# A change to a kernel

A Trainium2 kernel in Tile for eight cores. Each change is traced through the code before it is run; then its result is given, and at the end why.

## The inputs

From the reference program:

~~~python
kernel_name = 'mk_xattn_ffn_d1_seqx_r8_073fe8'
~~~

The reference program's inputs, by name, type and shape, before any split over the cores:

~~~text
x: bfloat16 [8, 128, 256]
ctx_512: bfloat16 [8, 128, 64]
L0_xattn_Wq: bfloat16 [256, 256]
L0_xattn_Wkv_expand: bfloat16 [512, 64]
L0_xattn_Wout: bfloat16 [256, 256]
L0_ffn_gate_weight: bfloat16 [8, 256]
L0_ffn_gate_lora_A: bfloat16 [16, 256]
L0_ffn_gate_lora_B: bfloat16 [8, 16]
L0_ffn_gate_up_proj: bfloat16 [8, 256, 256]
L0_ffn_down_proj: bfloat16 [8, 128, 256]
L0_ffn_gup_lora_A: bfloat16 [8, 16, 256]
L0_ffn_gup_lora_B: bfloat16 [8, 256, 16]
L0_ffn_down_lora_A: bfloat16 [8, 16, 128]
L0_ffn_down_lora_B: bfloat16 [8, 256, 16]
~~~

## The kernel

This version passes the check below.

~~~python
import math
from contextlib import ExitStack
import concourse.tile as tile
from concourse import mybir
from concourse.libnrt import (
    PhysicalAddress,
    get_dma_mask_from_physical,
    logical_to_physical_core_id,
)
BF = mybir.dt.bfloat16
F32 = mybir.dt.float32
U32 = mybir.dt.uint32
ALU = mybir.AluOpType
ACTF = mybir.ActivationFunctionType
AX = mybir.AxisListType
NEG = -1.0e30
EPS_HI = 207.0 / 4096.0
def input_shard_spec():
    ax = ("core_a", "core_b", "hbm")
    return {"x": (ax, None, None), "ctx_512": (ax, None, None)}
def kernel(tc, ins, outs):
    nc = tc.nc
    out = outs[0]
    V, S, G, T = nc.vector, nc.scalar, nc.gpsimd, nc.tensor
    with ExitStack() as stack:
        sb = stack.enter_context(tc.sbuf_pool(name="sb", bufs=1))
        ps = stack.enter_context(tc.psum_pool(name="ps", bufs=1))
        def st(shape, dt=BF, name=None):
            return sb.tile(shape, dt, name=name, tag=name)
        def bank(name, tag, dt=F32):
            return ps.tile([128, 512 if dt == F32 else 1024], dt, name=name, tag=tag)
        def mm(o, l, r, start=False):
            T.matmul(o, lhsT=l, rhs=r, start=start, stop=True, skip_group_check=True)
        def evac(eng, o, i):
            if eng is S:
                S.copy(o, i)
            else:
                eng.tensor_copy(o, i)
        x_sb = st([128, 256], name="x_sb")
        ctx_sb = st([128, 64], name="ctx_sb")
        wq_sb = st([128, 2, 256], name="wq_sb")
        wkv_sb = st([128, 4, 64], name="wkv_sb")
        wout_sb = st([128, 2, 256], name="wout_sb")
        gw_sb = st([8, 256], name="gw_sb")
        gA_sb = st([16, 256], name="gA_sb")
        gBT_sb = st([16, 8], name="gBT_sb")
        gup_sb = st([128, 2, 8, 256], name="gup_sb")
        down_sb = st([128, 8, 256], name="down_sb")
        uA_sb = st([128, 256], name="uA_sb")
        uB_sb = st([128, 2, 8, 16], name="uB_sb")
        dA_sb = st([128, 128], name="dA_sb")
        dB_sb = st([128, 2, 8, 16], name="dB_sb")
        mine = st([128, 256], name="mine")
        every = st([128, 7, 256], name="every")
        ident = st([128, 128], name="ident")
        maskS = st([128, 128], name="maskS")
        maskT = st([128, 128], name="maskT")
        cmat = st([128, 2, 256], name="cmat")
        o256 = st([128, 128], name="o256")
        msk = st([128, 2], F32, name="msk")
        msk2 = st([128, 2], F32, name="msk2")
        iota8 = st([128, 2, 8], F32, name="iota8")
        mhalf = st([128, 1], F32, name="mhalf")
        epc = st([128, 2], name="epc")
        eps = st([128, 1], F32, name="eps")
        vE = st([128, 16, 17], name="vE")
        dAp = st([128, 1152], name="dAp")
        ENG = mybir.EngineType
        with tc.manual_schedule():
            def ld(o, i, slow=False):
                nc.sync.dma_start(out=o, in_=i, allow_slow_non_contiguous=slow)
            ld(x_sb[:], ins["x"][0])
            ld(wkv_sb[:].rearrange("p c l -> p (c l)"), ins["L0_xattn_Wkv_expand"][:, :].rearrange("(p c) l -> p (c l)", p=128))
            ld(wq_sb[:], ins["L0_xattn_Wq"][:, :].rearrange("(c p) h -> p c h", p=128))
            ld(ctx_sb[:], ins["ctx_512"][0])
            ld(wout_sb[:], ins["L0_xattn_Wout"][:, :].rearrange("(c p) h -> p c h", p=128))
            ld(uA_sb[:], ins["L0_ffn_gup_lora_A"][:, :, :].rearrange("e r h -> (e r) h"))
            ld(dA_sb[:], ins["L0_ffn_down_lora_A"][:, :, :].rearrange("e r i -> (e r) i"))
            for c in range(2):
                ld(uB_sb[:, c], ins["L0_ffn_gup_lora_B"][:, c * 128:(c + 1) * 128, :].rearrange("e p r -> p e r"), slow=True)
            for c in range(2):
                ld(dB_sb[:, c], ins["L0_ffn_down_lora_B"][:, c * 128:(c + 1) * 128, :].rearrange("e p r -> p e r"), slow=True)
            ld(down_sb[:, 6:8], ins["L0_ffn_down_proj"][6:8].rearrange("e i h -> i e h"))
            for hc in range(2):
                ld(gup_sb[:, hc], ins["L0_ffn_gate_up_proj"][:, hc * 128:(hc + 1) * 128, :].rearrange("e p o -> p e o"))
            ld(down_sb[:, 0:6], ins["L0_ffn_down_proj"][0:6].rearrange("e i h -> i e h"))
            S.preload_act_table_set("natural_log_exp_and_others")
            wz = st([128, 128], name="wz")
            V.memset(wz[:], 0.0)
            V.memset(ident[:], 1.0)
            V.memset(maskS[:], 0.0)
            V.memset(maskT[:], 0.0)
            G.affine_select(out=ident[:], in_=ident[:], pattern=[[-1, 128]], compare_op=ALU.is_equal, fill=0.0, base=0, channel_multiplier=1)
            G.affine_select(out=maskS[:], in_=maskS[:], pattern=[[-1, 128]], compare_op=ALU.is_ge, fill=NEG, base=0, channel_multiplier=1)
            G.affine_select(out=maskT[:], in_=maskT[:], pattern=[[1, 128]], compare_op=ALU.is_ge, fill=NEG, base=0, channel_multiplier=-1)
            V.memset(eps[:], 1e-5)
            V.memset(mhalf[:], -0.5)
            V.memset(epc[:, 0:1], EPS_HI)
            V.memset(epc[:, 1:2], 16.0 * math.sqrt(1e-5) - EPS_HI)
            V.memset(vE[:, :, 16:17], 1.0)
            V.memset(o256[:], 1.0 / 256.0)
            for e2 in range(2):
                V.tensor_reduce(out=msk[:, e2:e2 + 1], in_=ident[:].rearrange("p (b e d) -> p e b d", e=2, d=16)[:, e2], axis=AX.XY, op=ALU.add)
            V.memset(cmat[:], -1.0 / 256.0)
            V.tensor_scalar_mul(msk2[:], msk[:], 2.0)
            G.dma_start(out=gw_sb[:], in_=ins["L0_ffn_gate_weight"][:, :])
            G.dma_start(out=gA_sb[:], in_=ins["L0_ffn_gate_lora_A"][:, :])
            G.dma_start(out=gBT_sb[:], in_=ins["L0_ffn_gate_lora_B"][:, :].rearrange("e r -> r e"), allow_slow_non_contiguous=True)
            G.iota(iota8[:], pattern=[[0, 2], [1, 8]], base=0, channel_multiplier=0, allow_small_or_imprecise_dtypes=True)
            G.affine_select(out=cmat[:], in_=cmat[:], pattern=[[128, 2], [-1, 256]], compare_op=ALU.not_equal, fill=255.0 / 256.0, base=0, channel_multiplier=1)
            G.memset(every[:].bitcast(F32), 0.0)
            G.memset(dAp[:].bitcast(F32), 0.0)
            gB2 = st([16, 8], name="gB2")
            G.tensor_scalar(out=gB2[:], in0=gBT_sb[:], scalar1=2.0, scalar2=None, op0=ALU.mult)
            cstack = ExitStack()
            cc = cstack.enter_context(tc.collective(replica_groups=[list(range(8))], shared_outs=[every[:]], sems=1))
            bc4 = lambda t: t[:].unsqueeze(1).to_broadcast([128, 4, 128])
            pS, pT = {}, {}
            def warm(o, n):
                for _ in range(n):
                    mm(o, ident[:], ident[:], start=True)
            for j in range(3):
                pS[j] = bank(f"pS{j}", f"s{j}")
                mm(pS[j][:], ident[:], bc4(maskS), start=True)
            pw = bank("p_warm", "m0")
            warm(pw[:, 0:128], 2)
            bs1 = st([128, 6], F32, name="bs1")
            mv1 = st([128, 2], F32, name="mv1")
            lv1 = st([128, 1], F32, name="lv1")
            rs1 = st([128, 1], F32, name="rs1")
            nmean = st([128, 1], name="nmean")
            xc = st([128, 256], name="xc")
            pmean = st([128, 1], name="pmean")
            ctxT = st([64, 128], name="ctxT")
            WkT = st([64, 256], name="WkT")
            WvT = st([64, 256], name="WvT")
            WqT = st([128, 2, 256], name="WqT")
            xn = st([128, 256], name="xn")
            xnT = st([128, 256], name="xnT")
            V.bn_stats(out=bs1[:], in_=x_sb[:])
            V.bn_aggr(out=mv1[:], in_=bs1[:])
            S.activation(out=lv1[:], in_=mv1[:, 1:2], func=ACTF.Ln, bias=eps[:])
            S.activation(out=rs1[:], in_=lv1[:], func=ACTF.Exp, scale=-0.5)
            V.tensor_scalar_mul(nmean[:], mv1[:, 0:1], -1.0)
            V.tensor_scalar(out=xc[:], in0=x_sb[:], scalar1=mv1[:, 0:1], scalar2=None, op0=ALU.subtract)
            p_kv = bank("p_kv", "m1", BF)
            for c in range(4):
                T.transpose(p_kv[0:64, c * 128:128 + c * 128], wkv_sb[:, c], ident[:])
            wv = p_kv[0:64, 0:512].rearrange("p (c n) -> p n c", c=4)
            for a in range(2):
                evac(S, WkT[:, a * 128:(a + 1) * 128].rearrange("q (r n c) -> q r n c", r=4, n=8, c=4), wv[:, 0:64].rearrange("q (r a n) c -> q a r n c", r=4, a=2)[:, a])
            V.tensor_scalar(out=xn[:], in0=x_sb[:], scalar1=mv1[:, 0:1], scalar2=rs1[:], op0=ALU.subtract, op1=ALU.mult)
            V.tensor_scalar_mul(pmean[:], nmean[:], -1.0)
            p_wq = [bank("p_wq0", "t1", BF), bank("p_wq1", "s3", BF)]
            p_x = bank("p_x", "t0", BF)
            def wqT(hc):
                for oc in range(2):
                    T.transpose(p_wq[hc][:, oc * 128:(oc + 1) * 128], wq_sb[:, oc, hc * 128:(hc + 1) * 128], ident[:])
            T.transpose(p_wq[0][0:64, 512:640], ctx_sb[:], ident[:])
            wqT(0)
            wqT(1)
            for hc in range(2):
                T.transpose(p_x[:, hc * 128:(hc + 1) * 128], xn[:, hc * 128:(hc + 1) * 128], ident[:])
            for hc in range(2):
                T.transpose(p_kv[:, 512 + hc * 128:640 + hc * 128], uA_sb[:, hc * 128:(hc + 1) * 128], ident[:])
            for hc in range(2):
                evac((V, S)[hc], WqT[:, hc].rearrange("p (a r x) -> p a r x", a=2, r=4), p_wq[hc][:, 0:256].rearrange("p (r a x) -> p a r x", r=4, a=2))
            evac(V, ctxT[:], p_wq[0][0:64, 512:640])
            evac(V, xnT[:], p_x[:, 0:256])
            pk = [bank("p_k0", "m0"), bank("p_k1", "s3")]
            for a in range(2):
                mm(pk[a][:, 0:128], WkT[:, a * 128:(a + 1) * 128], ctxT[:], start=True)
            kM = st([128, 2, 2, 128], name="kM")
            for e2 in range(2):
                S.activation(out=kM[:, 0, e2], in_=pk[0][:, 0:128], func=ACTF.Copy, scale=msk[:, e2:e2 + 1])
            V.tensor_tensor(out=kM[:, 1], in0=pk[1][:, 0:128].unsqueeze(1).to_broadcast([128, 2, 128]), in1=msk[:].unsqueeze(2).to_broadcast([128, 2, 128]), op=ALU.mult)
            pq = [bank("p_q0", "t0"), bank("p_q1", "t1")]
            for a in range(2):
                for hc in range(2):
                    mm(pq[a][:, 0:128], WqT[:, hc, a * 128:(a + 1) * 128], xnT[:, hc * 128:(hc + 1) * 128], start=(hc == 0))
            qT = st([128, 2, 128], name="qT")
            for a in range(2):
                evac((S, V)[a], qT[:, a], pq[a][:, 0:128])
            gF = st([128, 2, 8], F32, name="gF")
            gC = st([128, 2, 8], F32, name="gC")
            ghl = st([128, 2, 2, 8], name="ghl")
            gT = st([128, 2, 2, 9], name="gT")
            G.memset(gT[:, 0, :, 8:9], 1.0 / 256.0)
            Wg2 = st([128, 2, 9], name="Wg2")
            p_g0 = p_kv[:].bitcast(F32)[:, 400:416]
            for hc in range(2):
                mm(p_g0[:, hc * 8:hc * 8 + 8], gw_sb[:, hc * 128:(hc + 1) * 128], ident[0:8, 0:8], start=(hc == 0))
                mm(p_g0[:, hc * 8:hc * 8 + 8], gA_sb[:, hc * 128:(hc + 1) * 128], gB2[:])
            T.transpose(p_kv[:, 864:992], dA_sb[:], ident[:])
            evac(V, gF[:].rearrange("p a e -> p (a e)"), p_g0)
            uAT = st([128, 2, 128], name="uAT")
            evac(V, uAT[:].rearrange("p a b -> p (a b)"), p_kv[:, 512:768])
            V.tensor_copy(dAp[:].rearrange("p (e x) -> p e x", x=144)[:, :, 0:16], p_kv[:, 864:992].rearrange("p (e r) -> p e r", r=16))
            evac(G, ghl[:, 0], gF[:])
            G.tensor_tensor(out=ghl[:, 1], in0=gF[:], in1=ghl[:, 0], op=ALU.subtract)
            evac(S, WvT[:].rearrange("q (n c) -> q n c", c=4), wv[:, 64:128])
            def t_mask(j, tag):
                pT[j] = bank(f"pT{j}", tag)
                mm(pT[j][:], ident[:], bc4(maskT), start=True)
            pS[3] = bank("pS3", "s3")
            mm(pS[3][:], ident[:], bc4(maskS), start=True)
            for a in range(2):
                for j in range(4):
                    mm(pS[j][:, a * 256:(a + 1) * 256], qT[32 * j:32 * j + 32, a], kM[32 * j:32 * j + 32, a].rearrange("p e k -> p (e k)"))
            negm = st([128, 4, 4], name="negm")
            pj = {}
            def red(j):
                V.tensor_reduce(out=negm[:, j], in_=pS[j][:].rearrange("p (c k) -> p c k", c=4), axis=AX.X, op=ALU.max, negate=True)
            def madd_exp(j):
                for c in range(4):
                    mm(pT[j][:, c * 128:(c + 1) * 128], negm[:, j, c:c + 1].to_broadcast([128, 128]), ident[:])
                pj[j] = st([128, 4, 128], name=f"P{j}")
                S.activation(out=pj[j][:].rearrange("p c k -> p (c k)"), in_=pT[j][:], func=ACTF.Exp, scale=0.25)
            oN = st([128, 16, 16], name="oN")
            rcp = st([128, 16], F32, name="rcp")
            pO = {}
            def pvmm(j):
                if j % 2 == 0:
                    pO[j // 2] = bank(f"pO{j // 2}", ("m0", "t1")[j // 2])
                for c in range(4):
                    h = 4 * (j % 2) + c
                    mm(pO[j // 2][:, h * 17:(h + 1) * 17], pj[j][:, c], vE[:, 4 * j + c], start=(h == 0))
            def norm(i):
                pOv = pO[i][:, 0:136].rearrange("p (h d) -> p h d", d=17)
                V.reciprocal(rcp[:, 8 * i:8 * i + 8], pOv[:, :, 16])
                V.tensor_tensor(out=oN[:, 8 * i:8 * i + 8], in0=pOv[:, :, 0:16], in1=rcp[:, 8 * i:8 * i + 8].unsqueeze(2).to_broadcast([128, 8, 16]), op=ALU.mult)
            red(0)
            red(1)
            for j, t in ((0, "m0"), (1, "t1"), (2, "t0"), (3, "m1")):
                t_mask(j, t)
            for a in range(2):
                for e2 in range(2):
                    for j in range(4):
                        c = a * 2 + e2
                        mm(pT[j][:, c * 128:(c + 1) * 128], kM[32 * j:32 * j + 32, a, e2], qT[32 * j:32 * j + 32, a])
            p_v = bank("p_v", "s0")
            p_g = p_v[:, 400:512]
            madd_exp(0)
            madd_exp(1)
            mm(p_v[:, 0:256], ctxT[:], WvT[:], start=True)
            red(2)
            madd_exp(2)
            red(3)
            WoC = st([128, 2, 256], name="WoC")
            p_wc = {}
            def wc(a):
                p_wc[a] = bank(f"p_wc{a}", ("s1", "s0")[a])
                for oc in range(2):
                    mm(p_wc[a][:, 0:256], wout_sb[:, oc, a * 128:(a + 1) * 128], cmat[:, oc], start=(oc == 0))
            p_l = bank("p_l", "s2", BF)
            p_gm = p_l[:].bitcast(F32)[:, 448:456]
            for i in range(2):
                for hc in range(2):
                    mm(p_gm, o256[:], ghl[:, i, hc], start=(i == 0 and hc == 0))
            wc(0)
            madd_exp(3)
            dAm = st([128, 2, 128], name="dAm")
            evac(V, vE[:, :, 0:16], p_v[:, 0:256].rearrange("p (h d) -> p h d", d=16))
            V.tensor_tensor(out=gC[:], in0=gF[:], in1=p_gm.unsqueeze(1).to_broadcast([128, 2, 8]), op=ALU.subtract)
            evac(G, gT[:, 0, :, 0:8], gC[:])
            G.tensor_tensor(out=gT[:, 1, :, 0:8], in0=gC[:], in1=gT[:, 0, :, 0:8], op=ALU.subtract)
            for e2 in range(2):
                G.tensor_scalar(out=dAm[:, e2], in0=dA_sb[:], scalar1=msk[:, e2:e2 + 1], scalar2=None, op0=ALU.mult)
            evac(V, WoC[:, 0], p_wc[0][:, 0:256])
            pvmm(0)
            pvmm(1)
            wc(1)
            norm(0)
            evac(V, WoC[:, 1], p_wc[1][:, 0:256])
            dB2 = st([128, 256], name="dB2")
            uB2 = st([128, 2, 256], name="uB2")
            for c in range(2):
                T.transpose(p_l[:, c * 128:128 + c * 128], dB_sb[:, c].rearrange("p e r -> p (e r)"), ident[:])
                T.transpose(p_l[:, 256 + c * 128:384 + c * 128], uB_sb[:, c].rearrange("p e r -> p (e r)"), ident[:])
            S.preload_act_table_set("silu_and_others")
            S.activation(out=dB2[:], in_=p_l[:, 0:256], func=ACTF.Copy, scale=2.0)
            def uB(e2):
                if e2 == 0:
                    S.activation(out=uB2[:, e2], in_=p_l[:, 256:512], func=ACTF.Copy, scale=msk2[:, e2:e2 + 1])
                else:
                    V.tensor_scalar(out=uB2[:, e2], in0=p_l[:, 256:512], scalar1=msk2[:, e2:e2 + 1], scalar2=None, op0=ALU.mult)
            uB(0)
            pvmm(2)
            p_oT0 = bank("p_oT0", "m1", BF)
            p_s = bank("p_s", "s1", BF)
            plg = p_s[:].bitcast(F32)[:, 500:509]
            p_m = bank("p_m", "m0", BF)
            p_g2 = p_m[:].bitcast(F32)[:, 400:418]
            oT = st([128, 2, 128], name="oT")
            xT = st([128, 256], name="xT")
            for hc in range(2):
                T.transpose(p_s[:, 256 + hc * 128:384 + hc * 128], x_sb[:, hc * 128:(hc + 1) * 128], ident[:])
            pvmm(3)
            T.transpose(p_oT0[:, 0:128], oN[:, 0:8].rearrange("p h d -> p (h d)"), ident[:])
            px2 = [bank("px2a", "t0"), bank("px2b", "t1")]
            mm(px2[0][:, 0:128], xc[:, 0:128], ident[:], start=True)
            px = bank("px", "s3")
            for a in range(2):
                for oc in range(2):
                    w = wout_sb[:, oc, a * 128:(a + 1) * 128]
                    mm(p_g2[:, a * 9:a * 9 + 9], w, gT[:, 0, oc], start=(a == 0 and oc == 0))
            norm(1)
            evac(V, oT[:, 0], p_oT0[:, 0:128])
            Dm = st([128, 2, 256], name="Dm")
            p_d = bank("p_d", "s0")
            mm(p_d[:], ident[:], down_sb[:, 6:8].rearrange("p e h -> p (e h)"), start=True)
            def x2mm(a):
                for hc in range(2):
                    mm(px2[hc][:, 0:128], WoC[:, a, hc * 128:(hc + 1) * 128], oT[:, a])
                if a:
                    mm(px[:, 0:256], ident[:], nmean[:].to_broadcast([128, 256]))
                mm(px[:, 0:256], oT[:, a], WoC[:, a])
            T.transpose(p_s[:, 0:128], oN[:, 8:16].rearrange("p h d -> p (h d)"), ident[:])
            mm(px[:, 0:256], ident[:], x_sb[:], start=True)
            for i in range(2):
                mm(px[:, 256:257], ident[:], epc[:, i:i + 1])
            mm(px2[1][:, 0:128], xc[:, 128:256], ident[:], start=True)
            x2mm(0)
            evac(V, oT[:, 1], p_s[:, 0:128])
            evac(V, xT[:], p_s[:, 256:512])
            evac(V, Wg2[:].rearrange("p a e -> p (a e)"), p_g2)
            x2mm(1)
            mm(plg[:, 8:9], ident[:], pmean[:], start=True)
            for hc in range(2):
                for i in range(2):
                    mm(plg[:, 0:8], xT[:, hc * 128:(hc + 1) * 128], gT[:, i, hc, 0:8])
            for a in range(2):
                mm(plg, oT[:, a], Wg2[:, a])
            for e2 in range(2):
                mm(p_d[:, e2 * 256:(e2 + 1) * 256], dAm[96:128, e2], dB2[96:128])
            x2T = st([128, 2, 128], name="x2T")
            evac(S, x2T[:, 0], px2[0][:, 0:128])
            evac(V, x2T[:, 1], px2[1][:, 0:128])
            uB(1)
            sq = st([128, 257], name="sq")
            ve2 = st([128, 1], F32, name="ve2")
            rs2 = st([128, 1], F32, name="rs2")
            mx = st([128, 8], F32, name="mx")
            ix = st([128, 8], U32, name="ix")
            ixf = st([128, 2], F32, name="ixf")
            dz = st([128, 1], F32, name="dz")
            th = st([128, 1], F32, name="th")
            m12 = st([128, 2, 8], F32, name="m12")
            msd = st([128, 2, 8], F32, name="msd")
            wt = st([128, 8], F32, name="wt")
            mean2 = st([128, 1], F32, name="mean2")
            S.activation(out=sq[:], in_=px[:, 0:257], func=ACTF.Square, scale=1.0 / 16.0, accum_out=ve2[:])
            G.tensor_tensor(out=rs2[:], in0=ve2[:], in1=mhalf[:], op=ALU.pow)
            V.max(out=mx[:], in_=plg[:, 0:8])
            V.tensor_copy(mean2[:], plg[:, 8:9])
            V.max_index(out=ix[:], in_max=mx[:], in_values=plg[:, 0:8])
            V.tensor_scalar(out=dz[:], in0=mx[:, 0:1], scalar1=mx[:, 1:2], scalar2=0.5, op0=ALU.subtract, op1=ALU.mult)
            V.tensor_copy(ixf[:], ix[:, 0:2])
            V.tensor_tensor(out=m12[:], in0=iota8[:], in1=ixf[:].unsqueeze(2).to_broadcast([128, 2, 8]), op=ALU.is_equal)
            V.tensor_tensor(out=msd[:, 0], in0=m12[:, 0], in1=m12[:, 1], op=ALU.add)
            V.tensor_tensor(out=msd[:, 1], in0=m12[:, 0], in1=m12[:, 1], op=ALU.subtract)
            V.tensor_scalar(out=msd[:], in0=msd[:], scalar1=rs2[:], scalar2=0.5, op0=ALU.mult, op1=ALU.mult)
            pm = px2[0][:, 256:384]
            for hc in range(2):
                mm(pm, uAT[:, hc], x2T[:, hc], start=(hc == 0))
            mT = st([128, 128], name="mT")
            evac(S, mT[:], pm)
            pgs = [bank(f"pg{q}", t) for q, t in enumerate(("m0", "s1", "t1", "m1"))]
            def gup(q, hc, start=False):
                mm(pgs[q][:], x2T[:, hc], gup_sb[:, hc, 2 * q:2 * q + 2].rearrange("p e o -> p (e o)"), start=start)
            gup(0, 0, True)
            gup(0, 1)
            for q in range(4):
                mm(pgs[q][:], mT[32 * q:32 * q + 32], uB2[32 * q:32 * q + 32].rearrange("p e o -> p (e o)"), start=(q >= 1))
            def dm(e2):
                evac(S, Dm[:, e2], p_d[:, e2 * 256:(e2 + 1) * 256])
            for q in (1, 2):
                for hc in range(2):
                    gup(q, hc)
            gup(3, 0)
            sg, hw, ph, hT = {}, {}, {}, {}
            def silu(q):
                sg[q] = st([128, 2, 128], name=f"sg{q}")
                S.activation(out=sg[q][:], in_=pgs[q][:].rearrange("p (e c i) -> p e c i", e=2, c=2)[:, :, 0], func=ACTF.Silu, scale=rs2[:])
            def gate(q):
                hw[q] = st([128, 2, 128], name=f"hw{q}")
                ph[q] = bank(f"ph{q}", ("s2", "t0", "s0", "m0")[q], BF)
                for e2 in range(2):
                    e = 2 * q + e2
                    V.scalar_tensor_tensor(out=hw[q][:, e2], in0=sg[q][:, e2], scalar=wt[:, e:e + 1], in1=pgs[q][:, e2 * 256 + 128:e2 * 256 + 256], op0=ALU.mult, op1=ALU.mult)
                    T.transpose(ph[q][:, e2 * 128:(e2 + 1) * 128], hw[q][:, e2], ident[:])
            def hTe(q):
                hT[q] = st([128, 2, 128], name=f"hT{q}")
                evac(S, hT[q][:].rearrange("p e t -> p (e t)"), ph[q][:, 0:256])
            def down(q):
                for e2 in range(2):
                    e = 2 * q + e2
                    if q < 3:
                        mm(pz, dAp[:, e * 128:(e + 1) * 128], hT[q][:, e2], start=(e == 0))
                for e2 in range(2):
                    mm(px[:, 0:256], hT[q][:, e2], down_sb[:, 2 * q + e2] if q < 3 else Dm[:, e2])
            dm(0)
            S.activation(out=th[:], in_=dz[:], func=ACTF.Tanh, scale=rs2[:])
            dm(1)
            silu(0)
            V.scalar_tensor_tensor(out=wt[:], in0=msd[:, 1], scalar=th[:], in1=msd[:, 0], op0=ALU.mult, op1=ALU.add)
            silu(1)
            gate(0)
            gup(3, 1)
            silu(2)
            hTe(0)
            gate(1)
            silu(3)
            pz = ph[0][:].bitcast(F32)[:, 256:384]
            down(0)
            hTe(1)
            gate(2)
            hTe(2)
            down(1)
            gate(3)
            hTe(3)
            down(2)
            zT = st([128, 128], name="zT")
            evac(V, zT[:], pz)
            down(3)
            mm(px[:, 0:256], zT[:], dB2[:])
            S.activation(out=mine[:], in_=px[:, 0:256], func=ACTF.Identity, bias=mean2[:])
            n_in = 0
            for arm in tc.SwitchCoreId([mybir.EngineType.Pool], n=128):
                rank = arm.logical % 8
                dst = logical_to_physical_core_id(arm.logical - rank, arm.node_id_4)
                if rank:
                    cc.remote_dma(every[:, rank - 1], mine[:], remote_sem=cc.sems[0], pid=dst % 8, routing_id=PhysicalAddress.from_phys(dst).rid, dma_engine_mask=get_dma_mask_from_physical(arm.pa.phys, dst))
                else:
                    n = 0
                    for r in range(1, 8):
                        src = logical_to_physical_core_id(arm.logical + r, arm.node_id_4)
                        n += bin(get_dma_mask_from_physical(src, dst)).count("1")
                    cc.wait_entry_barrier(synchronizes=[every[:]])
                    cc.wait_inc(cc.sems[0], n, acquire=[every[:]])
            cstack.close()
        nc.sync.dma_start(out=out[0], in_=mine[:])
        nc.sync.dma_start(out=out[1:8].rearrange("r p f -> p r f"), in_=every[:])
~~~

## The check

Each version is built for the chip and then run in the instruction-level simulator with its race detector on. The run must end, and the outputs must be finite and agree with the reference within bounds. A version can fail by a data race, a semaphore race, a deadlock, NaN or inf, wrong values, a read of memory that it has not written, or a refusal by the build. The simulator fills memory that was never written with NaN and refuses most reads of bytes that still belong to an earlier tile. Tile gives a tile its slot at its first write; tiles of one tag take their slots in the order in which the code first writes them, while other ready work may be reordered; a deadlock over slots is found when the kernel is built.

## Change 1, to the kernel above

~~~diff
--- before.py
+++ after.py
@@ -110,6 +110,8 @@
             G.affine_select(out=cmat[:], in_=cmat[:], pattern=[[128, 2], [-1, 256]], compare_op=ALU.not_equal, fill=255.0 / 256.0, base=0, channel_multiplier=1)
             G.memset(every[:].bitcast(F32), 0.0)
             G.memset(dAp[:].bitcast(F32), 0.0)
+            dAm = st([128, 2, 128], name="dAm")
+            G.memset(dAm[0:96].bitcast(F32), 0.0)
             gB2 = st([16, 8], name="gB2")
             G.tensor_scalar(out=gB2[:], in0=gBT_sb[:], scalar1=2.0, scalar2=None, op0=ALU.mult)
             cstack = ExitStack()
@@ -198,6 +200,8 @@
             V.tensor_copy(dAp[:].rearrange("p (e x) -> p e x", x=144)[:, :, 0:16], p_kv[:, 864:992].rearrange("p (e r) -> p e r", r=16))
             evac(G, ghl[:, 0], gF[:])
             G.tensor_tensor(out=ghl[:, 1], in0=gF[:], in1=ghl[:, 0], op=ALU.subtract)
+            for e2 in range(2):
+                G.tensor_scalar(out=dAm[96:128, e2], in0=dA_sb[96:128], scalar1=msk[96:128, e2:e2 + 1], scalar2=None, op0=ALU.mult)
             evac(S, WvT[:].rearrange("q (n c) -> q n c", c=4), wv[:, 64:128])
             def t_mask(j, tag):
                 pT[j] = bank(f"pT{j}", tag)
@@ -259,26 +263,23 @@
                     mm(p_gm, o256[:], ghl[:, i, hc], start=(i == 0 and hc == 0))
             wc(0)
             madd_exp(3)
-            dAm = st([128, 2, 128], name="dAm")
             evac(V, vE[:, :, 0:16], p_v[:, 0:256].rearrange("p (h d) -> p h d", d=16))
             V.tensor_tensor(out=gC[:], in0=gF[:], in1=p_gm.unsqueeze(1).to_broadcast([128, 2, 8]), op=ALU.subtract)
             evac(G, gT[:, 0, :, 0:8], gC[:])
             G.tensor_tensor(out=gT[:, 1, :, 0:8], in0=gC[:], in1=gT[:, 0, :, 0:8], op=ALU.subtract)
-            for e2 in range(2):
-                G.tensor_scalar(out=dAm[:, e2], in0=dA_sb[:], scalar1=msk[:, e2:e2 + 1], scalar2=None, op0=ALU.mult)
             evac(V, WoC[:, 0], p_wc[0][:, 0:256])
             pvmm(0)
             pvmm(1)
-            wc(1)
             norm(0)
-            evac(V, WoC[:, 1], p_wc[1][:, 0:256])
             dB2 = st([128, 256], name="dB2")
             uB2 = st([128, 2, 256], name="uB2")
             for c in range(2):
                 T.transpose(p_l[:, c * 128:128 + c * 128], dB_sb[:, c].rearrange("p e r -> p (e r)"), ident[:])
                 T.transpose(p_l[:, 256 + c * 128:384 + c * 128], uB_sb[:, c].rearrange("p e r -> p (e r)"), ident[:])
+            wc(1)
+            S.activation(out=dB2[:], in_=p_l[:, 0:256], func=ACTF.Copy, scale=2.0)
             S.preload_act_table_set("silu_and_others")
-            S.activation(out=dB2[:], in_=p_l[:, 0:256], func=ACTF.Copy, scale=2.0)
+            evac(V, WoC[:, 1], p_wc[1][:, 0:256])
             def uB(e2):
                 if e2 == 0:
                     S.activation(out=uB2[:, e2], in_=p_l[:, 256:512], func=ACTF.Copy, scale=msk2[:, e2:e2 + 1])
@@ -293,10 +294,10 @@
             p_g2 = p_m[:].bitcast(F32)[:, 400:418]
             oT = st([128, 2, 128], name="oT")
             xT = st([128, 256], name="xT")
-            for hc in range(2):
-                T.transpose(p_s[:, 256 + hc * 128:384 + hc * 128], x_sb[:, hc * 128:(hc + 1) * 128], ident[:])
             pvmm(3)
             T.transpose(p_oT0[:, 0:128], oN[:, 0:8].rearrange("p h d -> p (h d)"), ident[:])
+            for hc in range(2):
+                T.transpose(p_s[:, 256 + hc * 128:384 + hc * 128], x_sb[:, hc * 128:(hc + 1) * 128], ident[:])
             px2 = [bank("px2a", "t0"), bank("px2b", "t1")]
             mm(px2[0][:, 0:128], xc[:, 0:128], ident[:], start=True)
             px = bank("px", "s3")
@@ -309,6 +310,8 @@
             Dm = st([128, 2, 256], name="Dm")
             p_d = bank("p_d", "s0")
             mm(p_d[:], ident[:], down_sb[:, 6:8].rearrange("p e h -> p (e h)"), start=True)
+            for e2 in range(2):
+                mm(p_d[:, e2 * 256:(e2 + 1) * 256], dAm[:, e2], dB2[:])
             def x2mm(a):
                 for hc in range(2):
                     mm(px2[hc][:, 0:128], WoC[:, a, hc * 128:(hc + 1) * 128], oT[:, a])
@@ -331,8 +334,6 @@
                     mm(plg[:, 0:8], xT[:, hc * 128:(hc + 1) * 128], gT[:, i, hc, 0:8])
             for a in range(2):
                 mm(plg, oT[:, a], Wg2[:, a])
-            for e2 in range(2):
-                mm(p_d[:, e2 * 256:(e2 + 1) * 256], dAm[96:128, e2], dB2[96:128])
             x2T = st([128, 2, 128], name="x2T")
             evac(S, x2T[:, 0], px2[0][:, 0:128])
             evac(V, x2T[:, 1], px2[1][:, 0:128])
@@ -401,7 +402,6 @@
                     mm(px[:, 0:256], hT[q][:, e2], down_sb[:, 2 * q + e2] if q < 3 else Dm[:, e2])
             dm(0)
             S.activation(out=th[:], in_=dz[:], func=ACTF.Tanh, scale=rs2[:])
-            dm(1)
             silu(0)
             V.scalar_tensor_tensor(out=wt[:], in0=msd[:, 1], scalar=th[:], in1=msd[:, 0], op0=ALU.mult, op1=ALU.add)
             silu(1)
@@ -416,6 +416,7 @@
             hTe(1)
             gate(2)
             hTe(2)
+            dm(1)
             down(1)
             gate(3)
             hTe(3)
~~~

### Trace

1. Hunks in order.
 - Hunk 1: `dAm` (SBUF, bf16 [128,2,128]) is created early; `G.memset(dAm[0:96].bitcast(F32), 0.0)` is added.
 - Hunk 2: two `G.tensor_scalar` fill `dAm[96:128, e2]`, after the `ghl` work.
 - Hunk 3: the old `dAm` tile and full-height fill go; `wc(1)` (bank `s0`) moves behind the `p_l` transposes (bank `s2`); the `dB2` copy goes before the silu preload; the `WoC[:, 1]` evacuation moves later.
 - Hunk 4: the `x_sb` transposes into `p_s` (tag `s1`) go behind `pvmm(3)` and the `p_oT0` transpose.
 - Hunks 5 and 6: the `p_d` (tag `s0`) correction matmuls move up and use all 128 rows.
 - Hunks 7 and 8: `dm(1)`, a ScalarE read of `p_d`, moves from before `silu(0)` to after `hTe(2)`.

2. Is the new `dAm` wholly written before its first read? The memset covers partitions 0 to 95, with 256 bf16 read as 128 fp32 words per row; the two scalar ops cover 96 to 127 for e2 = 0 and 1. All are on GpSimd in SBUF. `dA_sb` is loaded by sync and `msk` is written by VectorE earlier in the code. The tile has its own tag. The two writers touch disjoint partitions, so the warning about Q7 cores reading one another's rows does not arise. Closed by `dAm[96:128, e2]` meeting `dAm[0:96]`.

3. Do the 128-row products give the old values? Rows 0 to 95 of `dAm` are zero, and `dB2` is written on all 128 partitions from `p_l[:, 0:256]`, which the two `dB_sb` transposes fill with finite data. Rows 96 to 127 hold experts 6 and 7 (16 rows each), with `msk` selecting one per e2. The extra terms are 0. The lhsT and rhs partition ranges match, and `p_d` was opened with `start=True` over 512 columns just before. Values hold.

4. Is `wc(1)` safe in its new place? `p_wc[1]` takes `s0` from `p_v`, whose reader `evac(V, vE...)` stands earlier. Its own reader, `evac(V, WoC[:, 1], ...)`, stands before `mm(p_d[:], ...)`, the next first write of `s0`. So `s0` runs pS0, p_v, p_wc1, p_d with every reader ahead of the next writer. `WoC[:, 1]` is still written before `x2mm(1)`. Closed.

5. Does the Copy before the silu preload meet a wrong table? The Trainium skill's page on ScalarE activation LUTs says cheap functions, copy among them, appear in every set. Closed.

6. Do the moved `p_s` transposes break `s1`? Its previous holder `p_wc[0]` is read by `evac(V, WoC[:, 0], ...)` earlier. The columns 256:512 are written before `evac(V, xT[:], p_s[:, 256:512])`. The 1024-column bf16 bank also holds `plg`, whose `start=True` matmul comes later; a cleared bit does not lose data. Closed.

7. Who takes `s0` after `p_d`? `gate(q)` uses tags `("s2", "t0", "s0", "m0")`, so `ph[2]` has tag `s0`, and the pool has `bufs=1`. Its first write is the transpose in `gate(2)`, e2 = 0. The slot is free only once all readers of `p_d` are done: `dm(0)` and `dm(1)`.
 ScalarE order in the new code is: `dm(0)`, Tanh, `silu(0)`, `silu(1)`, `silu(2)`, `hTe(0)`, `silu(3)`, `hTe(1)`, `hTe(2)`, `dm(1)`, `hTe(3)`.
 For q = 0, `ph[0]` replaces `p_l` in `s2`, read by `uB(1)` earlier: fine. For q = 1, `ph[1]` replaces `px2[0]` in `t0`, read by the `mT` evacuation earlier: fine. For q = 3, `ph[3]` replaces `pgs[0]`, read by `silu(0)` and `gate(0)`: fine.
 For q = 2, the transpose into `ph[2]` waits for `dm(1)`. `dm(1)` is behind `hTe(2)` on ScalarE, whose queue is strict FIFO. `hTe(2)` reads `ph[2][:, 0:256]`, so it waits for that transpose. The cycle is transpose to `dm(1)` to `hTe(2)` to transpose.

8. Could `dm(1)` slip ahead of `hTe(2)`? The block is under `tc.manual_schedule()`, which by its name keeps the written order on each engine. Only a reorder of `dm(1)`, which depends on `p_d` alone, would break the cycle. The original has `dm(1)` well before `gate(2)`, so it had no such cycle.

9. The remaining consumer, `down(3)` with `Dm[:, 1]`, stands after `dm(1)`, so its data order is right; only the slot matters.

10. Finding: the data changes of hunks 1 to 6 hold. The slot cycle on `s0` is certain under written order and is met when the slots are assigned, before any value is computed. The forecast is a deadlock found at build; the small remaining chance is that the builder hoists `dm(1)`.

Verdict before the run: it deadlocks (chance of passing: 5 in 100).

### Result

The version deadlocked.

~~~text
concourse.bass_interp.DeadlockException: Deadlock detected!
Tile ph2_514 (needed by I-516, InstMatmult from kernel.py::392) is waiting for a slot of tag 's0' of pool 'ps' (bufs=1); all of that tag's slots are held by p_d_409.
If the tiles on a line above must be live at the same time, raise bufs= for their tag or give some of them another tag.
Core 0, ins I-518, InstMatmult from kernel.py::392 deadlocked waiting for instruction I-516, InstMatmult from kernel.py::392 to start in instruction I-518
Core 0, ins I-520, InstTensorCopy from kernel.py::36 deadlocked waiting for instruction I-516, InstMatmult from kernel.py::392 to complete in instruction I-520
Core 0, ins I-520, InstTensorCopy from kernel.py::36 deadlocked waiting for instruction I-518, InstMatmult from kernel.py::392 to complete in instruction I-520
Core 0, ins I-521, InstTensorCopy from kernel.py::36 deadlocked waiting for instruction I-520, InstTensorCopy from kernel.py::36 to start in instruction I-521
Core 0, ins I-522, InstMatmult from kernel.py::33 deadlocked waiting for instruction I-518, InstMatmult from kernel.py::392 to start in instruction I-522
Core 0, ins I-523, InstMatmult from kernel.py::33 deadlocked waiting for instruction I-522, InstMatmult from kernel.py::33 to start in instruction I-523
Core 0, ins I-524, InstMatmult from kernel.py::33 deadlocked waiting for instruction I-523, InstMatmult from kernel.py::33 to start in instruction I-524
Core 0, ins I-529, InstMatmult from kernel.py::392 deadlocked waiting for instruction I-525, InstMatmult from kernel.py::33 to start in instruction I-529
Core 0, ins I-531, InstMatmult from kernel.py::392 deadlocked waiting for instruction I-529, InstMatmult from kernels/tile
~~~

## Trying a fix

Step 7 found this fault. `ph2_514` is `ph[2]`, I-516 its first transpose in `gate(2)`, and `p_d_409` still holds `s0` for `dm(1)`. I-520 is `hTe(2)`, and I-521, waiting for I-520 to start, is likely `dm(1)`. The read must precede `gate(2)`.

~~~diff
--- before.py
+++ after.py
@@ -415,7 +415,7 @@
             down(0)
             hTe(1)
+            dm(1)
             gate(2)
             hTe(2)
-            dm(1)
             down(1)
             gate(3)
~~~

`dm(1)` now needs only the finished `p_d` matmuls and stands behind `hTe(1)`, whose transposes precede `gate(2)`. The last reader of `p_d` can therefore finish before `ph[2]` takes `s0`. `Dm[:, 1]` is still written before `down(3)`. No tile or byte is added. The earlier moves keep each reader before the next holder of `s0`, `s1` and `s2`, so the remaining risk is an unseen race or value fault in them. Chance of passing: 91 in 100.

The patched version passed the check.

The run confirms that the printed order builds and passes the check; the patched version was not run on a chip. The patch cures the fault and gives up only the place of `dm(1)` behind `hTe(2)`; the copy still follows all four `silu` calls. "The read must precede `gate(2)`" is stricter than the cycle asks: `dm(1)` has to stand ahead of `hTe(2)` on ScalarE, and nothing that `dm(1)` needs is in `gate(2)`. Even that holds only while `ph[2]` keeps `s0`: giving it a tag whose earlier readers are done is another place to mend. A `dm(1)` between `gate(2)` and `hTe(2)` was not run. No run tested the other hunks alone.

## Why change 1 failed

The rule that decides the case is that a new tile gets a slot with bufs=1 only after every reader of the old tile. It comes from the message and the code. The change put `dm(1)`, the last reader of `p_d`, behind `hTe(2)` on ScalarE, and `hTe(2)` waits for the transposes into `ph[2]`, which wait for the slot of `p_d`. Before the change the tag list was the same, but `dm(0)` and `dm(1)` both stood ahead of `silu(0)`, and so ahead of `gate(2)` and of every ScalarE copy that reads a `ph` tile.

On a chip. The build stops while the instructions are being ordered, so no program exists and nothing reaches a chip.

The trace in hindsight. The forecast was right. Step 7 decided it: it recounted the ScalarE order and found the ring. Step 8 rested partly on a name, that `tc.manual_schedule()` "by its name keeps the written order"; the message bears that out, since `dm(1)` was not hoisted. The early fill of `dAm` and the 128-row product into `p_d`, which steps 2 and 3 closed, also stand in the patched version, which passed.

To carry over. When a read of a pool tile is moved later under a manual schedule, find the tile that takes its slot next (with bufs=1, the next tile on that tag), and check that nothing the moved read must wait for, the instructions ahead of it on its engine included, needs that next tile, directly or through another engine.
